# A change to a kernel

A Trainium2 kernel in Tile for eight cores. Each change is traced through the code before it is run; then its result is given, and at the end why.

## The inputs

From the reference program:

~~~python
kernel_name = 'mk_recurrent_d1_jaxref_r4_e6720c'
~~~

The reference program's inputs, by name, type and shape, before any split over the cores:

~~~text
L0_attn_x: bfloat16 [1, 2048, 512]
L0_attn_W_DQ: bfloat16 [128, 512]
L0_attn_W_UQ: bfloat16 [2048, 128]
L0_attn_W_QR: bfloat16 [1024, 128]
L0_attn_W_DKV: bfloat16 [128, 512]
L0_attn_W_UK: bfloat16 [2048, 128]
L0_attn_W_UV: bfloat16 [2048, 128]
L0_attn_W_KR: bfloat16 [64, 512]
L0_attn_W_O: bfloat16 [512, 2048]
L0_ffn_weight: bfloat16 [512, 512]
L0_ffn_lora_A: bfloat16 [8, 16, 512]
L0_ffn_lora_B: bfloat16 [8, 512, 16]
L0_ffn_router_w: bfloat16 [8, 512]
~~~

## The kernel

This version passes the check below.

~~~python
import math
import ml_dtypes
import numpy as np
import concourse.bass as bass
import concourse.tile as tile
from concourse import mybir
BF = mybir.dt.bfloat16
F32 = mybir.dt.float32
ALU = mybir.AluOpType
ACT = mybir.ActivationFunctionType
ENG = mybir.EngineType
GROUP = [list(range(8))]
D = 512
H = 16
NQ = 256
SCALE = 1.0 / math.sqrt(192.0)
CLIP = 80.0
PIECES = ((3, 0), (2, 0), (1, 0), (0, 1), (0, 0))
LIMITS = (math.exp(60.0), 1.0e5)
HI = math.exp(CLIP * SCALE)
LO = math.exp(-CLIP * SCALE)
def input_shard_spec():
    eight = ("core_a", "core_b", "hbm")
    return {
        "L0_attn_W_UQ": (eight, None),
        "L0_attn_W_UK": (eight, None),
        "L0_attn_W_QR": (eight, None),
        "L0_attn_W_UV": (eight, None),
        "L0_attn_W_O": (None, eight),
        "L0_ffn_weight": (eight, None),
    }
def _consts():
    bf = ml_dtypes.bfloat16
    ident = np.eye(128)
    p = np.zeros((64, 64))
    prot = np.zeros((64, 64))
    for j in range(32):
        p[2 * j, j] = 1
        p[2 * j + 1, 32 + j] = 1
        prot[2 * j + 1, j] = -1
        prot[2 * j, 32 + j] = 1
    perm2 = np.zeros((128, 256))
    for b in range(2):
        perm2[64 * b : 64 * b + 64, 64 * b : 64 * b + 64] = p
        perm2[64 * b : 64 * b + 64, 128 + 64 * b : 128 + 64 * b + 64] = prot
    permk = np.zeros((128, 128))
    permk[:64] = np.concatenate([p, prot], axis=1)
    fold = np.tile(np.eye(64), (2, 2))
    cb = np.concatenate([ident, perm2, permk, fold], axis=1).astype(bf)
    inv = 10000.0 ** (-np.arange(0, 64, 2, dtype=np.float32) / 64)
    f = inv[np.arange(128) % 32]
    cfk = np.zeros((8, 128, 256), np.float32)
    cfq = np.zeros((8, 128, 512), np.float32)
    cm = np.zeros((8, 128, 16), np.float32)
    for r in range(8):
        ang = (8 * np.arange(NQ) + r).astype(np.float32)[None, :] * f[:, None]
        cfq[r, :, :256] = np.cos(ang)
        cfq[r, :, 256:] = np.sin(ang)
        ang = (256 * r + np.arange(NQ)).astype(np.float32)[None, :] * f[:64, None]
        cfk[r] = np.concatenate([np.cos(ang), np.sin(ang)], axis=0)
        cm[r] = HI * ((8 * np.arange(16)[None, :] + r) >= np.arange(128)[:, None])
    return cb, cfk, cfq.astype(bf), cm.astype(bf)
def kernel(tc: tile.TileContext, ins: dict, outs: list) -> None:
    nc = tc.nc
    out = outs[0]
    a = {k.replace("L0_", ""): v[:] for k, v in ins.items()}
    cb_np, cfk_np, cfq_np, cm_np = _consts()
    cb_d = nc.inline_tensor(cb_np, name="cbt")
    cfk_d = nc.inline_tensor(cfk_np, name="cfkt")
    cfq_d = nc.inline_tensor(cfq_np, name="cfqt")
    cm_d = nc.inline_tensor(cm_np, name="cmt")
    pid = nc.sync.partition_id()
    with (
        tc.sbuf_pool(name="w", bufs=1) as w,
        tc.sbuf_pool(name="work", bufs=2) as wk,
        tc.psum_pool(name="ps", bufs=2) as ps,
    ):
        wall = w.tile([128, 8, 512], BF, name="wall")
        kc = w.tile([128, 8, NQ], BF, name="kc")
        kr = w.tile([128, 8, NQ], BF, name="kr")
        cn = w.tile([128, 8, NQ], BF, name="cn")
        wfall = w.tile([128, 8, 4, 64], BF, name="wfall")
        bm = w.tile([128, 8, 2, D], BF, name="bm")
        ytiles = [w.tile([128, 8, D], BF, name=f"yall{i}") for i in range(2)]
        ylast = w.tile([128, 8, D], BF, name="ylast")
        rows = lambda t0, t1: (t0[0:64], t0[64:128], t1[0:64], t1[64:96], t1[96:128])
        yall, ysafe = rows(*ytiles), rows(wall, ylast)
        flags = w.tile([16, 8, 32], BF, name="flags")
        with (
            tc.collective(
                replica_groups=GROUP,
                shared_outs=[t[:] for t in (wall, kc, kr, cn, wfall, bm, flags, *ytiles, ylast)],
                sems=17,
            ) as cc,
        ):
            sems = iter(cc.sems)
            yall, ysafe = (dict(zip(PIECES, y)) for y in (yall, ysafe))
            with tc.manual_schedule(engines={ENG.PE, ENG.Activation, ENG.DVE, ENG.Pool, ENG.SP}):
                flag, with_maxima = body(
                    tc, nc, cc, sems, a, out, w, wk, ps, pid,
                    (cb_d, cfk_d, cfq_d, cm_d), (wall, kc, kr, cn, wfall, bm, flags, yall, ysafe),
                )
            unsafe = nc.values_load(flag, min_val=0, max_val=1)
            with tc.If(unsafe != 0, preferred_fallthrough_block=False):
                with_maxima()
def body(tc, nc, cc, sems, a, out, w, wk, ps, pid, consts, shared):
    cb_d, cfk_d, cfq_d, cm_d = consts
    wall, kc, kr, cn, wfall, bm, flags, yall, ysafe = shared
    def send(dst, src, pattern, **sizes):
        sem = next(sems)
        inc = cc.remote_dma_broadcast_einops(dst, src, remote_sem=sem, repeat=pattern, sizes=sizes or None)
        return lambda: cc.wait_inc(sem, inc, acquire=[dst])
    def load(eng, shape, name, src, dtype=BF):
        t = w.tile(shape, dtype, name=name)
        eng.dma_start(out=t[:], in_=src)
        return t
    def mine(src):
        return src[bass.ds(pid, 1)][0]
    heads = lambda ap: ap.rearrange("(h p) c -> p h c", p=128)
    x = a["attn_x"][0]
    cb = load(nc.scalar, [128, 640], "cb", cb_d[:])
    wkr = load(nc.sync, [64, D], "wkr", a["attn_W_KR"])
    wuq = load(nc.scalar, [128, 2, 128], "wuq", heads(a["attn_W_UQ"]))
    wuk = load(nc.scalar, [128, 2, 128], "wuk", heads(a["attn_W_UK"]))
    wqr = load(nc.scalar, [128, 128], "wqr", a["attn_W_QR"])
    xk = w.tile([128, 2, D], BF, name="xk")
    xkv = x.rearrange("(r b p) d -> r b p d", b=2, r=8)
    for b in range(2):
        nc.sync.dma_start(out=xk[:, b, :], in_=xkv[bass.ds(pid, 1), b][0])
    xq = w.tile([128, 2, D], BF, name="xq")
    xqv = x.rearrange("(b p r) d -> r b p d", b=2, r=8)
    nc.sync.dma_start(out=xq[:, 1, :], in_=xqv[bass.ds(pid, 1), 1][0])
    wdkv = load(nc.sync, [128, D], "wdkv", a["attn_W_DKV"])
    cfk = load(nc.sync, [128, 256], "cfk", mine(cfk_d), F32)
    wdq = load(nc.sync, [128, D], "wdq", a["attn_W_DQ"])
    cfq = load(nc.sync, [128, 512], "cfq", mine(cfq_d))
    cm = load(nc.sync, [128, 16], "cm", mine(cm_d))
    nc.scalar.preload_act_table_set("natural_log_exp_and_others")
    ident = cb[:, 0:128]
    perm2 = cb[:, 128:384]
    permk = cb[0:64, 384:512]
    fold = cb[:, 512:640]
    ones = w.tile([128, 128], BF, name="ones")
    nc.gpsimd.memset(ones[:], 1.0)
    eps = w.tile([128, 1], F32, name="eps")
    nc.vector.memset(eps[:], 1e-5)
    def bank(dt=F32, tag="S"):
        return ps.tile([128, 512 if dt == F32 else 1024], dt, tag=tag, name=tag, bufs=dict(S=4, O=2, M=2)[tag])
    def small(dt=F32):
        return bank(dt)
    def misc(dt=F32):
        return bank(dt, "M")
    zero = w.tile([128, 256], BF, name="zero")
    nc.vector.memset(zero[:], 0.0)
    def warm(n):
        t = bank(tag="O")
        for _ in range(n):
            nc.tensor.matmul(t[:, 0:256], zero[:, 0:128], zero[:], start=True, stop=True)
    warm(12)
    flat = lambda t: t.rearrange("p a b -> p (a b)")
    wkrT = w.tile([128, 4, 128], BF, name="wkrT")
    t = small()
    for k in range(4):
        nc.tensor.matmul(
            t[:, 128 * k : 128 * k + 128], wkr[:, 128 * k : 128 * k + 128], permk, start=True, stop=True
        )
    nc.scalar.copy(out=flat(wkrT[:]), in_=t[:])
    wme = w.tile([128, 512], BF, name="wme")
    twme = small()
    for u in range(2):
        nc.tensor.matmul(
            twme[:, 128 * u : 128 * u + 128], wuq[:, u, :], wuk[:, u, :], start=True, stop=True
        )
    nc.tensor.matmul(twme[:, 256:512], wqr[:], perm2, start=True, stop=True)
    nc.scalar.copy(out=wme[:], in_=twme[:])
    got_w = send(wall[:], wme[:], "R p f -> S p R f")
    warm(4)
    wdkvT = w.tile([128, 4, 128], BF, name="wdkvT")
    tdkv = misc(BF)
    for k in range(4):
        nc.tensor.transpose(tdkv[:, 128 * k : 128 * k + 128], wdkv[:, 128 * k : 128 * k + 128], ident)
    class Norm:
        def __init__(self, xt, name):
            self.x = xt
            self.st = w.tile([128, 2, 6], F32, name="st" + name)
            self.mv = w.tile([128, 2, 2], F32, name="mv" + name)
            self.rs = w.tile([128, 2], F32, name="rs" + name)
            self.xn = w.tile([128, 2, D], BF, name="xn" + name)
            self.xT = w.tile([128, 4, NQ], BF, name="xT" + name)
        def stats(self, b):
            nc.vector.bn_stats(out=self.st[:, b, :], in_=self.x[:, b, :])
        def aggr(self, *bs):
            for b in bs:
                nc.vector.bn_aggr(out=self.mv[:, b, :], in_=self.st[:, b, :])
        def rstd(self, bs):
            nc.scalar.activation(out=self.rs[:, bs], in_=self.mv[:, bs, 1], func=ACT.Ln, bias=eps[:])
            nc.scalar.activation(out=self.rs[:, bs], in_=self.rs[:, bs], func=ACT.Exp, scale=-0.5)
        def apply(self, *bs):
            for b in bs:
                nc.vector.tensor_scalar(
                    self.xn[:, b, :], self.x[:, b, :], self.mv[:, b, 0:1], self.rs[:, b : b + 1],
                    ALU.subtract, ALU.mult,
                )
        def transpose(self, b, copy, t):
            for k in range(4):
                nc.tensor.transpose(
                    t[:, 128 * k : 128 * k + 128], self.xn[:, b, 128 * k : 128 * k + 128], ident
                )
            copy(
                out=self.xT[:, :, 128 * b : 128 * b + 128],
                in_=t[:, 0:512].rearrange("p (a b) -> p a b", a=4),
            )
    nk, nq = Norm(xk, "k"), Norm(xq, "q")
    for b in range(2):
        nk.stats(b)
        nk.aggr(b)
        nk.rstd(slice(b, b + 1))
    nc.scalar.copy(out=flat(wdkvT[:]), in_=tdkv[:, 0:512])
    warm(1)
    nk.apply(0, 1)
    nk.transpose(0, nc.vector.tensor_copy, small(BF))
    nk.transpose(1, nc.scalar.copy, small(BF))
    nq.stats(1)
    nq.aggr(1)
    nq.rstd(slice(1, 2))
    nq.apply(1)
    wdqT = w.tile([128, 4, 128], BF, name="wdqT")
    tdq = misc(BF)
    for k in range(4):
        nc.tensor.transpose(tdq[:, 128 * k : 128 * k + 128], wdq[:, 128 * k : 128 * k + 128], ident)
    warm(1)
    kc_me = w.tile([128, NQ], BF, name="kc_me")
    kr_me = w.tile([128, NQ], BF, name="kr_me")
    cn_me = w.tile([128, NQ], BF, name="cn_me")
    t = small()
    for k in range(4):
        nc.tensor.matmul(t[:, 0:NQ], wdkvT[:, k, :], nk.xT[:, k, :], start=k == 0, stop=k == 3)
    nc.scalar.copy(out=kc_me[:], in_=t[:, 0:NQ])
    got_kc = send(kc[:], kc_me[:], "R p f -> S p R f")
    t = small()
    for k in range(4):
        nc.tensor.matmul(t[:, 0:NQ], wkrT[:, k, :], nk.xT[:, k, :], start=k == 0, stop=k == 3)
    parts = wk.tile([128, NQ], BF, name="parts")
    nc.vector.tensor_tensor(parts[:], t[:, 0:NQ], cfk[:], ALU.mult)
    nc.scalar.copy(out=flat(wdqT[:]), in_=tdq[:, 0:512])
    nq.transpose(1, nc.vector.tensor_copy, small(BF))
    t = small()
    nc.tensor.matmul(t[:, 0:NQ], fold, parts[:], start=True, stop=True)
    nc.scalar.copy(out=kr_me[:], in_=t[:, 0:NQ])
    got_kr = send(kr[:], kr_me[:], "R p f -> S p R f")
    first_late = cc.last_trigger
    t = small(BF)
    for b in range(2):
        nc.tensor.transpose(t[:, 128 * b : 128 * b + 128], kc_me[:, 128 * b : 128 * b + 128], ident)
    nc.scalar.copy(out=cn_me[:], in_=t[:, 0:256])
    got_cn = send(cn[:], cn_me[:], "R p f -> S p R f")
    def follow(dma):
        tc.add_manual_dep(
            dma.ins, first_late.ins.name,
            mybir.DependencyInfo(mybir.DependencyClass.Sync, mybir.DependencyReason.DATA),
            reason="after the keys",
        )
    follow(nc.sync.dma_start(out=xq[:, 0, :], in_=xqv[bass.ds(pid, 1), 0][0]))
    wf = w.tile([64, D], BF, name="wf")
    follow(nc.sync.dma_start(out=wf[:], in_=a["ffn_weight"]))
    la = load(nc.sync, [128, D], "la", a["ffn_lora_A"].rearrange("e r d -> (e r) d"))
    rw = load(nc.sync, [8, D], "rw", a["ffn_router_w"])
    wo = load(nc.sync, [128, 4, 256], "wo", a["attn_W_O"].rearrange("(t p) c -> p t c", p=128))
    wuv = load(nc.sync, [128, 2, 128], "wuv", heads(a["attn_W_UV"]))
    lb = w.tile([128, 4, 8, 16], BF, name="lb")
    for k in range(4):
        nc.sync.dma_start(
            out=lb[:, k],
            in_=a["ffn_lora_B"][:, 128 * k : 128 * k + 128, :].rearrange("e p r -> p e r"),
        )
    xe = w.tile([128, 4, 256], BF, name="xe")
    xev = x.rearrange("(c q r) (h e) -> r h q c e", c=4, r=8, h=2)
    for h in range(2):
        nc.sync.dma_start(out=xe[64 * h : 64 * h + 64], in_=xev[bass.ds(pid, 1), h][0])
    xs = w.tile([128, 2, 128], BF, name="xs")
    xsv = x[0:512].rearrange("(v q r) (h e) -> r h q v e", v=2, r=8, h=4)
    for h in range(4):
        nc.sync.dma_start(out=xs[32 * h : 32 * h + 32], in_=xsv[bass.ds(pid, 1), h][0])
    xqT = nq.xT
    cq = w.tile([128, NQ], BF, name="cq")
    def q_latent(b, t):
        for k in range(4):
            nc.tensor.matmul(
                t[:, 0:128], wdqT[:, k, :], xqT[:, k, 128 * b : 128 * b + 128], start=k == 0, stop=k == 3
            )
        nc.vector.tensor_copy(out=cq[:, 128 * b : 128 * b + 128], in_=t[:, 0:128])
    q_latent(1, small())
    got_w()
    qc = w.tile([128, H, NQ], BF, name="qc")
    qr = w.tile([128, 8, NQ], BF, name="qr")
    def q_content(c, g, tile_=misc):
        cols = slice(64 * c, 64 * c + 64)
        t = tile_()
        for u in range(8):
            nc.tensor.matmul(
                t[:, 64 * u : 64 * u + 64], wall[:, u, 128 * g : 128 * g + 128], cq[:, cols],
                start=True, stop=True,
            )
        yield
        (nc.vector.tensor_copy if c < 2 or g and c < 3 else nc.scalar.copy)(
            out=qc[:, 8 * g : 8 * g + 8, cols], in_=t[:].rearrange("p (h q) -> p h q", q=64)
        )
    def q_rope(c, g, tile_=misc):
        cols = slice(64 * c, 64 * c + 64)
        t = tile_()[:].rearrange("p (v u q) -> p v u q", v=2, u=4)
        for v in range(2):
            for u in range(4):
                nc.tensor.matmul(
                    t[:, v, u], wall[:, 4 * g + u, 256 + 128 * v : 384 + 128 * v], cq[:, cols],
                    start=True, stop=True,
                )
        yield
        parts = wk.tile([128, 2, 4, 64], BF, name="qparts")
        for v in range(2):
            nc.vector.tensor_tensor(
                parts[:, v], t[:, v],
                cfq[:, 256 * v + 64 * c : 256 * v + 64 * c + 64].unsqueeze(1).to_broadcast([128, 4, 64]),
                ALU.mult,
            )
        nc.vector.tensor_tensor(qr[:, 4 * g : 4 * g + 4, cols], parts[:, 0], parts[:, 1], ALU.add)
    def q_turn():
        nq.stats(0)
        nq.aggr(0)
        yield
        nq.rstd(slice(0, 1))
        yield
        nq.apply(0)
        yield
    def q_late():
        nq.transpose(0, nc.vector.tensor_copy, misc(BF))
        yield
    def q_late2():
        q_latent(0, misc())
        yield
    def run(*tasks):
        for t in tasks:
            next(t)
        for t in tasks:
            next(t, None)
    for g in range(2):
        run(q_rope(3, g, lambda: bank(tag="O")), q_content(3, g, small))
    state = {}
    def share_ffn():
        wf_me = w.tile([128, 4, 64], BF, name="wf_me")
        t = misc(BF)
        for k in range(4):
            nc.tensor.transpose(
                t[:, 64 * k : 64 * k + 64], wf[:, 128 * k : 128 * k + 128], ident[0:64, 0:64]
            )
        yield
        nc.vector.tensor_copy(out=flat(wf_me[:]), in_=t[:, 0:256])
        state["wf"] = send(wfall[:], wf_me[:], "R p k f -> S p R k f")
    woT = w.tile([128, 2, D], BF, name="woT")
    b_me = w.tile([128, 2, D], BF, name="b_me")
    def turn_wo(u):
        t = misc(BF)
        for k in range(4):
            nc.tensor.transpose(t[:, 128 * k : 128 * k + 128], wo[:, k, 128 * u : 128 * u + 128], ident)
        yield
        nc.vector.tensor_copy(out=woT[:, u, :], in_=t[:, 0:512])
    def absorb_vo(u):
        t = misc()
        nc.tensor.matmul(t[:], wuv[:, u, :], woT[:, u, :], start=True, stop=True)
        yield
        nc.scalar.copy(out=b_me[:, u, :], in_=t[:])
        if u == 1:
            state["bm"] = send(bm[:], b_me[:], "R p v f -> S p R v f")
    laT = w.tile([128, 4, 136], BF, name="laT")
    lbT = w.tile([128, D], BF, name="lbT")
    axT = w.tile([128, 2, 128], BF, name="axT")
    gate = w.tile([128, 4, 256], F32, name="gate")
    def turn_a():
        t = misc(BF)
        for k in range(4):
            nc.tensor.transpose(t[:, 136 * k : 136 * k + 128], la[:, 128 * k : 128 * k + 128], ident)
            nc.tensor.transpose(
                t[:, 136 * k + 128 : 136 * k + 136], rw[:, 128 * k : 128 * k + 128], ident[0:8, 0:8]
            )
        yield
        nc.vector.tensor_copy(out=flat(laT[:]), in_=t[:, 0:544])
    def turn_b():
        t = misc(BF)
        for u in range(4):
            nc.tensor.transpose(
                t[:, 128 * u : 128 * u + 128], lb[:, u].rearrange("p e r -> p (e r)"), ident
            )
        yield
        nc.vector.tensor_copy(out=lbT[:], in_=t[:, 0:512])
    ax = w.tile([128, 2, 8, 16], BF, name="ax")
    def route():
        t = misc()[:, 0:272].rearrange("p (b f) -> p b f", b=2)
        for b in range(2):
            for k in range(4):
                nc.tensor.matmul(
                    t[:, b], xqT[:, k, 128 * b : 128 * b + 128], laT[:, k, :], start=k == 0, stop=k == 3
                )
        yield
        lg = wk.tile([128, 2, 8], F32, name="lg")
        nc.vector.tensor_copy(out=lg[:], in_=t[:, :, 128:136])
        axu = wk.tile([128, 2, 128], F32, name="axu")
        nc.scalar.copy(out=axu[:], in_=t[:, :, 0:128])
        top = wk.tile([128, 2, 8], F32, name="top")
        for b in range(2):
            nc.vector.max(out=top[:, b], in_=lg[:, b])
        dl = wk.tile([128, 2, 8], F32, name="dl")
        nc.vector.tensor_tensor(dl[:], lg[:], top[:, :, 0:1].to_broadcast([128, 2, 8]), ALU.subtract)
        pr = wk.tile([128, 2, 8], F32, name="pr")
        nc.scalar.activation(out=pr[:], in_=dl[:], func=ACT.Exp)
        two = wk.tile([128, 2, 8], F32, name="two")
        nc.vector.memset(two[:, :, 2:8], -3.0e38)
        nc.vector.tensor_copy(out=two[:, :, 0:2], in_=top[:, :, 0:2])
        rest = wk.tile([128, 2, 8], F32, name="rest")
        for b in range(2):
            nc.vector.match_replace(
                out=rest[:, b], in_to_replace=two[:, b], in_values=lg[:, b], imm_value=-3.0e38
            )
        keep = wk.tile([128, 2, 8], F32, name="keep")
        nc.vector.tensor_tensor(keep[:], lg[:], rest[:], ALU.not_equal)
        yield
        wd = wk.tile([128, 2, 8], F32, name="wd")
        nc.vector.tensor_tensor(wd[:], pr[:], keep[:], ALU.mult)
        sm = wk.tile([128, 2], F32, name="sm")
        nc.vector.reduce_sum(out=sm[:], in_=wd[:], axis=mybir.AxisListType.X)
        rc = wk.tile([128, 2], F32, name="rc")
        nc.vector.reciprocal(out=rc[:], in_=sm[:])
        for b in range(2):
            nc.vector.tensor_scalar(wd[:, b], wd[:, b], rc[:, b : b + 1], 2.0, ALU.mult, ALU.mult)
        for b in range(2):
            nc.vector.tensor_tensor(
                ax[:, b], axu[:, b].rearrange("p (e r) -> p e r", e=8),
                wd[:, b].unsqueeze(2).to_broadcast([128, 8, 16]), ALU.mult,
            )
    def route_end():
        t = misc(BF)
        for b in range(2):
            nc.tensor.transpose(
                t[:, 128 * b : 128 * b + 128], ax[:, b].rearrange("p e r -> p (e r)"), ident
            )
        yield
        nc.vector.tensor_copy(out=flat(axT[:]), in_=t[:, 0:256])
    def gate_of(b):
        if b == 1:
            state["wf"]()
        z = misc()
        for u in range(2):
            c = 2 * b + u
            if c:
                groups = [[(slice(64 * c, 64 * c + 64), 256 * u, 256, 64 * h, h) for h in range(2)]]
            else:
                groups = [
                    [(slice(32 * v, 32 * v + 32), 128 * v, 128, 32 * h, h) for h in range(4)] for v in range(2)
                ]
            for parts, k in [(parts, k) for parts in groups for k in range(5)]:
                for q, col, n, p, h in parts:
                    o = z[p : p + q.stop - q.start, col : col + n]
                    if k < 4:
                        rhs = wfall[:, n // 64 * h : n // 64 * h + n // 64, k, :]
                        nc.tensor.matmul(o, xqT[:, k, q], rhs, start=k == 0, stop=False)
                    else:
                        nc.tensor.matmul(
                            o, axT[:, b, q.start - 128 * b : q.stop - 128 * b], lbT[:, n * h : n * h + n],
                            start=False, stop=True,
                        )
        yield
        zc = wk.tile([128, 512], F32, name="zc")
        sg = wk.tile([128, 512], F32, name="sgate")
        nc.vector.tensor_scalar(zc[:], z[:], -80.0, None, ALU.max)
        yield
        nc.scalar.activation(out=sg[:], in_=zc[:], func=ACT.Exp, scale=-1.0)
        yield
        nc.scalar.activation(out=sg[:], in_=sg[:], func=ACT.Ln, bias=1.0)
        yield
        nc.scalar.activation(out=sg[:], in_=sg[:], func=ACT.Exp, scale=-1.0)
        nc.gpsimd.tensor_tensor(
            gate[:, 2 * b : 2 * b + 2, :], zc[:].rearrange("p (a b) -> p a b", a=2),
            sg[:].rearrange("p (a b) -> p a b", a=2), ALU.mult,
        )
    lo, hi = slice(0, 64), slice(64, 128)
    def blk(tile_, j, rows):
        return tile_[rows, j // 2, 128 * (j % 2) : 128 * (j % 2) + 128]
    def width(c, j):
        return 64 - 16 * max(0, j - 4 * c)
    def scores(pair):
        tiles = []
        for c, j in pair:
            wd = width(c, j)
            q = slice(64 * c + 64 - wd, 64 * c + 64)
            s = [bank(), bank()]
            for g in range(2):
                nc.tensor.matmul(
                    s[g][:, 0 : 8 * wd], blk(kc, j, slice(0, 128)), qc[:, 8 * g : 8 * g + 8, q],
                    start=True, stop=False,
                )
            tiles.append((c, j, wd, q, s))
        for c, j, wd, q, s in tiles:
            for g, rows in enumerate((lo, hi)):
                nc.tensor.matmul(
                    s[g][:, 0 : 8 * wd], blk(kr, j, rows), qr[rows, :, q], start=False, stop=True
                )
        return tiles
    def exps(c, j, wd, q, s):
        pt = wk.tile([128, 1024], BF, name="pt", bufs=6)
        for g in range(2):
            nc.scalar.activation(
                out=pt[:, 8 * wd * g : 8 * wd * g + 8 * wd], in_=s[g][:, 0 : 8 * wd], func=ACT.Exp, scale=SCALE
            )
        return pt
    def clip(p3, diagonal):
        if diagonal:
            nc.vector.scalar_tensor_tensor(
                out=p3[:, :, 0:16], in0=p3[:, :, 0:16], scalar=LO,
                in1=cm[:].unsqueeze(1).to_broadcast([128, p3.shape[1], 16]), op0=ALU.max, op1=ALU.min,
            )
            p3 = p3[:, :, 16:]
        if p3.shape[2]:
            nc.vector.tensor_scalar(p3, p3, HI, LO, ALU.min, ALU.max)
    def soft(c, j, wd, pt):
        p3 = pt[:, 0 : 16 * wd].rearrange("p (h q) -> p h q", h=H)
        clip(p3, j >= 4 * c)
        odd = j % 2
        key = ("acc", c, odd)
        if j < 2:
            state[key] = p3
        elif j < 4:
            first, state[key] = state[key], wk.tile([128, H, 64], BF, name=f"acc{odd}")
            (nc.gpsimd if odd else nc.vector).tensor_tensor(state[key][:], first, p3, ALU.add)
        else:
            acc = state[key][:, :, 64 - wd :]
            (nc.gpsimd if odd and j < 4 * c + 3 else nc.vector).tensor_tensor(acc, acc, p3, ALU.add)
        return p3
    def half_blocks(v):
        return [[(0, 32), (1, 32)], [(2, 32), (3, 16)]] if v else [[(0, 32), (1, 16)]]
    def half_scores(v):
        banks = []
        for blocks in half_blocks(v):
            pair = [bank(), bank()]
            for j, wd in blocks:
                q = slice(32 * v + 32 - wd, 32 * v + 32)
                for g in range(2):
                    o = pair[g][:, 256 * (j % 2) : 256 * (j % 2) + 8 * wd]
                    nc.tensor.matmul(
                        o, blk(kc, j, slice(0, 128)), qc[:, 8 * g : 8 * g + 8, q],
                        start=(j, wd) == blocks[0], stop=False,
                    )
            banks.append((blocks, pair))
        for blocks, pair in banks:
            for j, wd in blocks:
                q = slice(32 * v + 32 - wd, 32 * v + 32)
                for g, rows in enumerate((lo, hi)):
                    o = pair[g][:, 256 * (j % 2) : 256 * (j % 2) + 8 * wd]
                    nc.tensor.matmul(o, blk(kr, j, rows), qr[rows, :, q], start=False, stop=(j, wd) == blocks[1])
        return banks
    def half_soft(v, banks):
        out_ = []
        for blocks, pair in banks:
            pt = wk.tile([128, 2, 512], BF, name="pth", bufs=4)
            n = 256 + 8 * blocks[1][1]
            for g in range(2):
                nc.scalar.activation(out=pt[:, g, 0:n], in_=pair[g][:, 0:n], func=ACT.Exp, scale=SCALE)
            for j, wd in blocks:
                ps_ = []
                for g in range(2):
                    p3 = pt[:, g, 256 * (j % 2) : 256 * (j % 2) + 8 * wd].rearrange("p (h q) -> p h q", h=8)
                    clip(p3, j >= 2 * v)
                    ps_.append(p3)
                out_.append((j, wd, ps_))
        return out_
    def half_values(v, probs_):
        o = bank(tag="O")[:].rearrange("p (h q) -> p h q", q=32)
        l = misc()[:].rearrange("p (h q) -> p h q", q=32)
        n = len(probs_)
        for dst, sums in ((l, True), (o, False)):
            for g in range(2):
                for i, (j, wd, ps_) in enumerate(probs_):
                    nc.tensor.matmul(
                        dst[:, 8 * g : 8 * g + 8, 32 - wd :], ones[:] if sums else blk(cn, j, slice(0, 128)),
                        ps_[g], start=i == 0, stop=i == n - 1,
                    )
        return o, l
    def half_normalise(v, o, l):
        oT = wk.tile([128, H, 32], BF, name="oTh")
        rl = wk.tile([128, 512], F32, name="rl")[:].rearrange("p (h q) -> p h q", q=32)
        steps = [invert(rl[:, hs], l[:, hs]) for hs in (slice(0, 8), slice(8, 16))]
        for _ in range(2):
            for step in steps:
                next(step, None)
        for g in range(2):
            hs = slice(8 * g, 8 * g + 8)
            nc.vector.tensor_tensor(oT[:, hs], o[:, hs], rl[:, hs], ALU.mult)
        return oT
    def store(dst, y, row, parts):
        send(dst, y[:], "R (h p) f -> S p R (h f)", h=parts)()
        n = dst.shape[0]
        half = n // 2 if row == 512 else n
        put(dst[0:half], row)
        if waiting:
            put(*waiting.pop())
        if half < n:
            waiting.append((dst[half:n], row + 8 * half))
    waiting = []
    def put(src, row):
        n = 8 * src.shape[0]
        nc.sync.dma_start(out=out[0][row : row + n].rearrange("(q r) d -> q r d", r=8), in_=src)
    def half_project(v, oT, ys=yall):
        t = misc()
        for u in range(H):
            for h in range(4):
                nc.tensor.matmul(
                    t[32 * h : 32 * h + 32, 0:128], oT[:, u, :],
                    bm[:, u % 8, u // 8, 128 * h : 128 * h + 128], start=u == 0, stop=u == H - 1,
                )
        sg = wk.tile([128, 128], F32, name="sgh")
        nc.vector.tensor_tensor(sg[:], t[:, 0:128], gate[:, 0, 128 * v : 128 * v + 128], ALU.mult)
        y = wk.tile([128, 128], BF, name="yh")
        nc.vector.tensor_tensor(y[:], sg[:], xs[:, v, :], ALU.add)
        store(ys[0, v], y, 256 * v, 4)
    def values(c, j, p3):
        wd = width(c, j)
        if j == 0:
            state["o", c] = [
                bank(tag="O")[:].rearrange("p (h q) -> p h q", q=64) for _ in range(2)
            ]
        first, last = j == 0, j == 4 * c + 3
        o0, o1 = (o[:, :, 64 - wd :] for o in state["o", c])
        for g, o in enumerate((o0, o1)):
            nc.tensor.matmul(
                o, blk(cn, j, slice(0, 128)), p3[:, 8 * g : 8 * g + 8, :], start=first, stop=last
            )
    def release(c):
        osb = state["osb", c] = wk.tile([128, H, 64], F32, name="osb", bufs=1)
        for g in range(2):
            (nc.vector.tensor_copy if g else nc.scalar.copy)(out=osb[:, 8 * g : 8 * g + 8, :], in_=state["o", c][g])
    watch = w.tile([128, 2, 10], F32, name="watch")
    nc.vector.memset(watch[:], 0.0)
    turns = iter(range(10))
    def invert(dst, src):
        i = next(turns)
        nc.scalar.activation(out=dst, in_=src, func=ACT.Ln, accum_out=watch[:, 1, i : i + 1])
        yield
        nc.scalar.activation(out=dst, in_=dst, func=ACT.Exp, scale=-1.0, accum_out=watch[:, 0, i : i + 1])
    def combine(c):
        acc = state["acc", c, 0]
        nc.vector.tensor_tensor(acc[:], acc[:], state["acc", c, 1][:], ALU.add)
        state["oT", c] = wk.tile([128, H, 64], BF, name="oT", bufs=3)
    def normalise(c, g):
        hs = slice(8 * g, 8 * g + 8)
        l = misc()
        nc.tensor.matmul(
            l[:], ones[:], state["acc", c, 0][:, hs].rearrange("p h q -> p (h q)"), start=True, stop=True
        )
        yield
        rl = wk.tile([128, 512], F32, name="rl")
        for _ in invert(rl[:], l[:]):
            pass
        yield
        src = state["osb", c][:, hs] if ("osb", c) in state else state["o", c][g]
        nc.vector.tensor_tensor(
            state["oT", c][:, hs], src, rl[:].rearrange("p (h q) -> p h q", q=64), ALU.mult
        )
    def project(c, ys=yall):
        if c == 3 and ys is yall:
            state["bm"]()
        oT = state["oT", c]
        t = misc()
        for u in range(H):
            for h in range(2):
                nc.tensor.matmul(
                    t[64 * h : 64 * h + 64, 0:256], oT[:, u, :],
                    bm[:, u % 8, u // 8, 256 * h : 256 * h + 256], start=u == 0, stop=u == H - 1,
                )
        yield
        sg = wk.tile([128, 256], F32, name="sg")
        nc.vector.tensor_tensor(sg[:], t[:, 0:256], gate[:, c, :], ALU.mult)
        y = wk.tile([128, 256], BF, name="y")
        nc.vector.tensor_tensor(y[:], sg[:], xe[:, c, :], ALU.add)
        store(ys[c, 0], y, 512 * c, 2)
    def with_maxima():
        never = w.tile([128, 16], F32, name="never")
        nc.vector.tensor_scalar(never[:], cm[:], 0.0, -1.0e30, ALU.is_equal, ALU.mult)
        def clipped(c, j, g):
            wd = width(c, j)
            q = slice(64 * c + 64 - wd, 64 * c + 64)
            rows = (lo, hi)[g]
            s = bank()
            o = s[:, 0 : 8 * wd]
            nc.tensor.matmul(
                o, blk(kc, j, slice(0, 128)), qc[:, 8 * g : 8 * g + 8, q], start=True, stop=False
            )
            nc.tensor.matmul(o, blk(kr, j, rows), qr[rows, :, q], start=False, stop=True)
            sc = wk.tile([128, 512], F32, name="zc")[:].rearrange("p (h q) -> p h q", h=8)
            nc.vector.tensor_scalar(
                sc[:, :, 64 - wd :], o.rearrange("p (h q) -> p h q", h=8), CLIP, -CLIP, ALU.min, ALU.max
            )
            if j >= 4 * c:
                d = sc[:, :, 64 - wd : 80 - wd]
                nc.vector.tensor_tensor(d, d, never[:].unsqueeze(1).to_broadcast([128, 8, 16]), ALU.add)
            return sc[:, :, 64 - wd :], wd
        for c in (3, 2, 1, 0):
            oT = state["oT", c] = wk.tile([128, H, 64], BF, name="oT", bufs=3)
            for g in range(2):
                hs = slice(8 * g, 8 * g + 8)
                top = wk.tile([128, 2, 4, 64], BF, name="qparts")[:].rearrange("p v u q -> p (v u) q")
                nc.vector.memset(top, -1.0e30)
                for j in range(4 * c + 4):
                    sc, wd = clipped(c, j, g)
                    nc.vector.tensor_tensor(top[:, :, 64 - wd :], top[:, :, 64 - wd :], sc, ALU.max)
                t = misc(BF)
                for k in range(4):
                    nc.tensor.transpose(
                        t[:, 128 * k : 128 * k + 128], flat(top)[:, 128 * k : 128 * k + 128], ident
                    )
                rows = wk.tile([128, 4], F32, name="rowmax")
                nc.vector.reduce_max(
                    out=rows[:], in_=t[:, 0:512].rearrange("p (k n) -> p k n", k=4), axis=mybir.AxisListType.X
                )
                rep = wk.tile([128, 2, 512], BF, name="pth", bufs=4)[:, 0].rearrange("p (k n) -> p k n", k=4)
                nc.vector.tensor_copy(out=rep, in_=rows[:].unsqueeze(2).to_broadcast([128, 4, 128]))
                t = misc()
                for k in range(4):
                    nc.tensor.matmul(t[:, 128 * k : 128 * k + 128], rep[:, k, :], ident, start=True, stop=True)
                m = wk.tile([128, 512], F32, name="sgate")[:].rearrange("p (h q) -> p h q", h=8)
                nc.vector.tensor_copy(out=flat(m), in_=t[:])
                o = bank(tag="O")[:].rearrange("p (h q) -> p h q", q=64)
                l = misc()[:].rearrange("p (h q) -> p h q", q=64)
                for j in range(4 * c + 4):
                    sc, wd = clipped(c, j, g)
                    nc.vector.tensor_tensor(sc, sc, m[:, :, 64 - wd :], ALU.subtract)
                    p = wk.tile([128, 2, 512], BF, name="pth", bufs=4)[:, 0].rearrange("p (h q) -> p h q", h=8)
                    nc.scalar.activation(out=p[:, :, 64 - wd :], in_=sc, func=ACT.Exp, scale=SCALE)
                    for dst, lhs in ((o, blk(cn, j, slice(0, 128))), (l, ones[:])):
                        nc.tensor.matmul(
                            dst[:, :, 64 - wd :], lhs, p[:, :, 64 - wd :], start=j == 0, stop=j == 4 * c + 3
                        )
                rl = wk.tile([128, 512], F32, name="rl")[:].rearrange("p (h q) -> p h q", h=8)
                nc.scalar.activation(out=rl, in_=l, func=ACT.Ln)
                nc.scalar.activation(out=rl, in_=rl, func=ACT.Exp, scale=-1.0)
                nc.vector.tensor_tensor(oT[:, hs], o, rl, ALU.mult)
            if c:
                for _ in project(c, ysafe):
                    pass
            else:
                for v in (1, 0):
                    half_project(v, oT[:, :, 32 * v : 32 * v + 32], ysafe)
    got_kc()
    got_kr()
    got_cn()
    order = (3, 2, 1)
    pairs = [((c, j), (c, j + 1)) for c in order for j in range(0, 4 * c + 4, 2)]
    first_of = {c: next(i for i, p in enumerate(pairs) if p[0][0] == c) for c in order}
    n = len(pairs)
    work = [
        q_content(2, 0), q_rope(2, 0),
        q_content(2, 1), q_rope(2, 1),
        None, None,
        q_turn(), share_ffn(),
        turn_wo(0), turn_a(),
        turn_wo(1), q_late(),
        q_late2(), route(),
        absorb_vo(0), turn_b(),
        absorb_vo(1), q_rope(1, 0),
        route_end(), normalise(3, 0),
        normalise(3, 1), q_rope(1, 1),
        gate_of(1), q_content(1, 0),
        q_content(1, 1), gate_of(0),
        q_rope(0, 0), q_content(0, 0),
        q_content(0, 1), None,
        q_rope(0, 1), normalise(2, 0),
        normalise(2, 1), project(3),
        None, None,
    ]
    open_ = ([], [])
    def go_on(side):
        for t in reversed(list(open_[side])):
            if next(t, "end") == "end":
                open_[side].remove(t)
    def start_task(side):
        task = work.pop(0)
        if task is not None:
            next(task)
            open_[side].append(task)
    probs, done_v = {}, 0
    def values_until(m):
        nonlocal done_v
        while done_v < m:
            c, j = pairs[done_v][0]
            for u, p3 in zip(pairs[done_v], probs.pop(done_v)):
                values(*u, p3)
            done_v += 1
            if j == 4 * c + 2 and c > 1:
                release(c)
    for b in range(n):
        c = pairs[b][0][0]
        go_on(1)
        t0, t1 = scores(pairs[b])
        start_task(0)
        pt0 = exps(*t0)
        p0 = soft(*t0[:3], pt0)
        pt1 = exps(*t1)
        p1 = soft(*t1[:3], pt1)
        go_on(0)
        probs[b] = (p0, p1)
        values_until(b)
        if c < 3 and b == first_of[c]:
            combine(c + 1)
        start_task(1)
    def finish(*tasks):
        for t in tasks:
            for _ in t:
                pass
    assert not work
    finish(*open_[0], *open_[1])
    s1 = half_scores(1)
    values_until(n)
    pr2 = project(2)
    next(pr2)
    combine(1)
    e0, e1 = (normalise(1, g) for g in range(2))
    next(e0)
    p1 = half_soft(1, s1)
    finish(pr2)
    next(e0)
    s0 = half_scores(0)
    next(e1)
    next(e1)
    finish(e0, e1)
    ol1 = half_values(1, p1)
    p0 = half_soft(0, s0)
    t1 = half_normalise(1, *ol1)
    pr1 = project(1)
    next(pr1)
    ol0 = half_values(0, p0)
    finish(pr1)
    t0 = half_normalise(0, *ol0)
    far = w.tile([128, 2], F32, name="far")
    nc.vector.reduce_max(out=far[:], in_=watch[:], axis=mybir.AxisListType.X)
    flag_me = w.tile([16, 32], BF, name="flag_me")
    for i, limit in enumerate(LIMITS):
        nc.vector.tensor_scalar(
            flag_me[:, 16 * i : 16 * i + 16], far[0:16, i : i + 1].to_broadcast([16, 16]), limit, None, ALU.is_gt
        )
    got_flags = send(flags[:], flag_me[:], "R p f -> S p R f")
    half_project(1, t1)
    half_project(0, t0)
    got_flags()
    flag = w.tile([1, 1], mybir.dt.int32, name="flag")
    anyone = w.tile([1, 1], F32, name="anyone")
    nc.vector.reduce_max(out=anyone[:], in_=flags[0:1], axis=mybir.AxisListType.XY)
    nc.vector.tensor_copy(out=flag[:], in_=anyone[:])
    return flag[0:1, 0:1], with_maxima
~~~

## The check

Each version is built for the chip and then run in the instruction-level simulator with its race detector on. The run must end, and the outputs must be finite and agree with the reference within bounds. A version can fail by a data race, a semaphore race, a deadlock, NaN or inf, wrong values, a read of memory that it has not written, or a refusal by the build. The simulator fills memory that was never written with NaN and refuses most reads of bytes that still belong to an earlier tile. Tile gives a tile its slot at its first write; tiles of one tag take their slots in the order in which the code first writes them, while other ready work may be reordered; a deadlock over slots is found when the kernel is built.

## Change 1, to the kernel above

~~~diff
--- before.py
+++ after.py
@@ -485,23 +485,36 @@
         return tile_[rows, j // 2, 128 * (j % 2) : 128 * (j % 2) + 128]
     def width(c, j):
         return 64 - 16 * max(0, j - 4 * c)
-    def scores(pair):
+    def crossed(dsts, weights, data, start, stop):
+        for turn in range(2):
+            for rows, g in ((lo, turn), (hi, 1 - turn)):
+                nc.tensor.matmul(
+                    dsts[g], weights[rows], data[g][rows], start=start and not turn, stop=stop and bool(turn)
+                )
+    def scores(pair, narrow):
         tiles = []
-        for c, j in pair:
+        def rope(c, j, wd, q, s):
+            for g, rows in enumerate((lo, hi)):
+                nc.tensor.matmul(
+                    s[g][:, 0 : 8 * wd], blk(kr, j, rows), qr[rows, :, q], start=False, stop=True
+                )
+        for i, (c, j) in enumerate(pair):
             wd = width(c, j)
             q = slice(64 * c + 64 - wd, 64 * c + 64)
             s = [bank(), bank()]
-            for g in range(2):
-                nc.tensor.matmul(
-                    s[g][:, 0 : 8 * wd], blk(kc, j, slice(0, 128)), qc[:, 8 * g : 8 * g + 8, q],
-                    start=True, stop=False,
-                )
             tiles.append((c, j, wd, q, s))
-        for c, j, wd, q, s in tiles:
-            for g, rows in enumerate((lo, hi)):
-                nc.tensor.matmul(
-                    s[g][:, 0 : 8 * wd], blk(kr, j, rows), qr[rows, :, q], start=False, stop=True
-                )
+            dsts = [s[g][:, 0 : 8 * wd] for g in range(2)]
+            data = [qc[:, 8 * g : 8 * g + 8, q] for g in range(2)]
+            if narrow:
+                crossed(dsts, blk(kc, j, slice(0, 128)), data, True, False)
+                rope(*tiles[i])
+            else:
+                for g in range(2):
+                    nc.tensor.matmul(dsts[g], blk(kc, j, slice(0, 128)), data[g], start=True, stop=False)
+                start_task(i)
+        if not narrow:
+            for t in tiles:
+                rope(*t)
         return tiles
     def exps(c, j, wd, q, s):
         pt = wk.tile([128, 1024], BF, name="pt", bufs=6)
@@ -619,18 +632,20 @@
         y = wk.tile([128, 128], BF, name="yh")
         nc.vector.tensor_tensor(y[:], sg[:], xs[:, v, :], ALU.add)
         store(ys[0, v], y, 256 * v, 4)
-    def values(c, j, p3):
+    def values(c, j, p3, narrow):
         wd = width(c, j)
         if j == 0:
             state["o", c] = [
                 bank(tag="O")[:].rearrange("p (h q) -> p h q", q=64) for _ in range(2)
             ]
         first, last = j == 0, j == 4 * c + 3
-        o0, o1 = (o[:, :, 64 - wd :] for o in state["o", c])
-        for g, o in enumerate((o0, o1)):
-            nc.tensor.matmul(
-                o, blk(cn, j, slice(0, 128)), p3[:, 8 * g : 8 * g + 8, :], start=first, stop=last
-            )
+        dsts = [o[:, :, 64 - wd :] for o in state["o", c]]
+        data = [p3[:, 8 * g : 8 * g + 8, :] for g in range(2)]
+        if narrow:
+            crossed(dsts, blk(cn, j, slice(0, 128)), data, first, last)
+        else:
+            for g in range(2):
+                nc.tensor.matmul(dsts[g], blk(cn, j, slice(0, 128)), data[g], start=first, stop=last)
     def release(c):
         osb = state["osb", c] = wk.tile([128, H, 64], F32, name="osb", bufs=1)
         for g in range(2):
@@ -784,30 +799,33 @@
             next(task)
             open_[side].append(task)
     probs, done_v = {}, 0
-    def values_until(m):
+    def values_until(m, narrow=False):
         nonlocal done_v
         while done_v < m:
             c, j = pairs[done_v][0]
             for u, p3 in zip(pairs[done_v], probs.pop(done_v)):
-                values(*u, p3)
+                values(*u, p3, narrow)
             done_v += 1
             if j == 4 * c + 2 and c > 1:
                 release(c)
     for b in range(n):
         c = pairs[b][0][0]
         go_on(1)
-        t0, t1 = scores(pairs[b])
-        start_task(0)
+        narrow = b % 2 == 0
+        t0, t1 = scores(pairs[b], narrow)
+        if narrow:
+            start_task(0)
         pt0 = exps(*t0)
         p0 = soft(*t0[:3], pt0)
         pt1 = exps(*t1)
         p1 = soft(*t1[:3], pt1)
         go_on(0)
         probs[b] = (p0, p1)
-        values_until(b)
+        values_until(b, not narrow)
         if c < 3 and b == first_of[c]:
             combine(c + 1)
-        start_task(1)
+        if narrow:
+            start_task(1)
     def finish(*tasks):
         for t in tasks:
             for _ in t:
~~~

### Trace

1. Hunks in order.
- `crossed` is new: four matmuls of 64 contraction rows each, onto `dsts[0]` and `dsts[1]`, weights and data sliced by `lo`/`hi`.
- `scores` gains `narrow`. When true, it uses `crossed` and then `rope` per tile (tag S, 4 slots). When false, it keeps the full matmuls and calls `start_task(i)` after each tile's content matmuls.
- `values` gains `narrow`; its dsts are the two O banks, with weights from `cn`.
- `values_until` passes `narrow`, default False. The main loop sets `narrow = b % 2 == 0`, moves both task starts on odd trips, and gives `values_until` the opposite flag.

2. Names and shapes. `start_task` is defined later in `body`, but before the loop calls `scores`, so the closure finds it. `values` is called only from `values_until`, and `scores` only from the loop. `blk(kc, j, slice(0, 128))` is [128, 128], so `weights[lo]` is [64, 128] at partition 0 and `weights[hi]` is [64, 128] at partition 64. `data[g][rows]` is [64, 8, wd] on the same partitions. Stationary and moving operands therefore share a start partition of 0 or 64, both legal row positions. The output is 8·wd ≤ 512 fp32, one bank.

3. Does the arithmetic still sum to the full contraction? Turn 0 writes lo of g=0 to `dsts[0]` and hi of g=1 to `dsts[1]`. Turn 1 writes lo of g=1 to `dsts[1]` and hi of g=0 to `dsts[0]`. Each destination gets both halves. `start` is on turn 0 only and `stop` on turn 1 only, once per destination. `rope` then adds with `start=False`. In `values`, `first` and `last` pass through the same way. In program order the sums are right.

4. Task order and dependencies. `work` holds 36 entries for n = 8 + 6 + 4 = 18 trips, two per trip in either mode, so `assert not work` holds. The tasks that move are those of odd trips.
- b=5: `q_late` transposes `nq.xn` of block 0. `q_turn` starts at b=3, runs `rstd` in `go_on(0)` of b=3 and `apply` in that of b=4, so the write is issued first.
- b=7: `absorb_vo(0)` needs `woT[:, 0]`, copied in b=4.
- b=9: `route_end` needs `ax`, finished by `go_on(1)` of b=8. `normalise(3, 0)` needs `combine(3)`, run in b=8 since `first_of[2]` is 8, and `osb`, released by `values_until(8)` in b=8.
- b=11: `gate_of(1)` needs `axT` (b=9) and `lbT` (b=8).
- b=15: `normalise(2, 0)` needs `combine(2)`, run at b=14.
Every producer is emitted earlier.

5. Could the M slots deadlock under the fixed schedule? On an odd trip, two M tiles can be first written before `go_on(0)`. `go_on(1)` at the top has already issued the reader of the previous side-1 tile: `route`'s copies, `q_rope`'s multiplies, `gate_of`'s `tensor_scalar`. The preceding `go_on(0)` issued the side-0 reader. At most two M tiles are open, and the tag has two slots. The new task calls claim no S or O tile. On S, a pair still claims four banks, read by `exps` in the same trip. The slot question closes.

6. Next, the order of matmuls against row tiles. Before the change, content matmuls used all 128 rows, and `rope` put lo on `s[0]` and hi on `s[1]`. No bank received lo and hi pieces side by side. Trip b=0 is narrow, pair (3,0),(3,1), wd = 64. The PE queue for the first tile now reads:
 - M1: lo → s[0], start
 - M2: hi → s[1], start
 - M3: lo → s[1]
 - M4: hi → s[0], `stop=False`
 - M5: lo → s[0] (`rope`, g=0)
 - M6: hi → s[1] (`rope`, g=1)

7. Can M4 and M5 write `s[0]` at once? M4 uses rows 64-127 and M5 rows 0-63. The Trainium skill's TensorE page describes row-tiled matmuls as concurrent, with starts about 4 ns apart and LDWEIGHTS pulled ahead when row groups differ. M5 waits for its rows only on M3, not on M4. N = 512 keeps M4 streaming for about 213 ns warm, so the two overlap, both writing all 128 partitions of one bank with accumulation. M2 and M3 are a similar pair on `s[1]`: M3's rows free when M1 ends, a few ns before M2 does.

8. Does in-order completion of matmuls close this? It orders starts and ends, but an end a few ns after another still leaves most of both streams overlapped. The Trainium skill's PSUM page says different row tiles cannot access one bank at the same time, that software must keep them apart, and that two such writes into one bank × quadrant raise `PSUM_COLLISION`, or give silently wrong sums at 1-2 columns per matmul. Here the columns number 128 to 512, well above that.

9. Is there a wait between them? No other engine touches `s[0]` between M4 and M5: the first reader is the activation in `exps`, after `rope`. Nothing is emitted between `crossed(dsts, blk(kc, ...), data, True, False)` and `rope(*tiles[i])`. Tile leaves two TensorE accesses to one bank to queue order alone, which is not sufficient across row tiles. `tc.manual_schedule` adds no line that orders them. The question stays open as a fault.

10. The same in `values`. Trip b=1 calls `values_until(1, True)`, so pair 0 is narrow: for j=0, lo→o0, hi→o1, lo→o1, hi→o0; then for j=1, lo→o0 directly after. Again adjacent hi and lo matmuls share a bank without a wait. This repeats on every odd trip, while the scores case recurs on every even one, down to b=16 with pair (1,4),(1,5), wd = 64 and 48.

11. Other row-sliced spots. `half_scores` keeps lo on `pair[0]` and hi on `pair[1]`, preceded by full-row matmuls, so rows in common order them. `half_project` and `project` use column tiles on disjoint partitions. In `turn_a`, the transpose of `rw` (8 rows) shares its rows with those of `la`. These do not create a lo/hi pair on one bank.

12. Weighing. Tasks, slots, flags and shapes hold, and no semaphore changes. In-order arithmetic would give right values, so a check that took PE writes as strictly serial would let the version through; that is the main chance of a pass. What the printed lines show is unordered concurrent writes by two row tiles into one PSUM bank, first at M2/M3 and most plainly at M4/M5 in trip 0. The forecast is a PSUM bank conflict, reported as a data race, before any wrong number reaches an output.

Verdict before the run: it fails with a data race (chance of passing: 20 in 100).

### Result

The version failed with a data race.

~~~text
concourse.bass_interp.WorkerRaceCondition: Worker process crashed during simulation: 1 (exit code 1), 2 (exit code 1), 3 (exit code 1), 4 (exit code 1), 6 (exit code 1), 7 (exit code 1), 8 (exit code 1)
Worker 1 raised bass_rust.PsumBankConflict: PSUM bank conflict (core 0): PE WRITE(S_364) and the earlier PE WRITE(S_364) both use PSUM bank 5, partitions 0-31, and nothing orders them: the earlier instruction is PE instruction #188 and engine PE is only synchronized with PE instructions through #184. PSUM collision: two Tensor Engine matmuls from different row tiles (stationary operands at SBUF partitions 64 and 0, tiling mode 64x128) write the same PSUM bank quadrant (partitions 0-127 and 0-127) without ordering. The PE array runs different row tiles of one tiling mode concurrently; on trn2 t [cut]
Prior Instruction I-366 :  PE Matmult wait:S[Activation_88]>=16 out=[dt.float32@S_364_set:[[512, 128], [1, 512]]] in=[dt.bfloat16@qc_303_set+264384:[[4096, 64], [256, 8], [1, 64]], dt.bfloat16@kc_106_set+131072:[[2048, 64], [1, 128]]] start_tensor_calc=True stop_tensor_calc=False tile_size=(64, 128) tile_position=(64, 0) ldweights=False  layer=timed_kernel
Current Instruction I-367 :  PE Matmult out=[dt.float32@S_364_set:[[512, 128], [1, 512]]] in=[dt.bfloat16@qc_303_set+2240:[[4096, 64], [256, 8], [1, 64]], dt.bfloat16@kc_106_set:[[2048, 64], [1, 128]]] start_tensor_calc=False stop_tensor_calc=False tile_size=(64, 128) tile_position=(0, 0) ldweights=False  layer=timed_kernel
Prior Instruction Traceback:
File "kernel.py", line 99, in kernel
flag, with_maxima = body(
File "kernel.py", line 815, in body
t0, t1 = scores(pairs[b], narrow)
File "kernel.py", line 509, in scores
crossed(dsts, blk(kc, j, slice(0, 128)), data, True, False)
~~~

## Trying a fix

Step 7 found it. I-366 is M2 (rows 64-127, start True) and I-367 is M3 (rows 0-63) of trip 0, both on S_364, `s[1]`. PE is synchronized through #184, short of #188. M4/M5 and consecutive `crossed` calls in `values` need the same completion waits.

~~~diff
--- before.py
+++ after.py
@@ -486,17 +486,28 @@
     def width(c, j):
         return 64 - 16 * max(0, j - 4 * c)
+    def behind(mm):
+        tc.add_manual_dep(
+            mm.ins, state["crossed"].ins.name,
+            mybir.DependencyInfo(mybir.DependencyClass.Sync, mybir.DependencyReason.DATA),
+            reason="row tiles share a bank",
+        )
     def crossed(dsts, weights, data, start, stop):
         for turn in range(2):
             for rows, g in ((lo, turn), (hi, 1 - turn)):
-                nc.tensor.matmul(
+                mm = nc.tensor.matmul(
                     dsts[g], weights[rows], data[g][rows], start=start and not turn, stop=stop and bool(turn)
                 )
+                if rows is lo and "crossed" in state:
+                    behind(mm)
+                state["crossed"] = mm
     def scores(pair, narrow):
         tiles = []
         def rope(c, j, wd, q, s):
             for g, rows in enumerate((lo, hi)):
-                nc.tensor.matmul(
+                mm = nc.tensor.matmul(
                     s[g][:, 0 : 8 * wd], blk(kr, j, rows), qr[rows, :, q], start=False, stop=True
                 )
+                if narrow and g == 0:
+                    behind(mm)
         for i, (c, j) in enumerate(pair):
             wd = width(c, j)
~~~

M3 waits for M2, M5 for M4, and each later `crossed` call for the preceding call's last matmul, so no bank switches row tile unordered; the two matmuls inside a turn still use separate banks. No tile or space is added, and every wait looks backwards. The main risk is that a Sync dependency from PE to PE is reduced to queue order. Full-row matmuls following narrow ones on the O banks are a smaller risk. Chance of passing: 72 in 100.

The patched version failed with a data race.

~~~text
concourse.bass_interp.WorkerRaceCondition: Worker process crashed during simulation: 1 (exit code 1), 2 (exit code 1), 3 (exit code 1), 4 (exit code 1), 5 (exit code 1), 6 (exit code 1), 7 (exit code 1), 8 (exit code 1)
Worker 1 raised bass_rust.PsumBankConflict: PSUM bank conflict (core 0): PE WRITE(S_364) and the earlier PE WRITE(S_364) both use PSUM bank 5, partitions 0-31, and nothing orders them: the earlier instruction is PE instruction #188 and engine PE is only synchronized with PE instructions through #184. PSUM collision: two Tensor Engine matmuls from different row tiles (stationary operands at SBUF partitions 64 and 0, tiling mode 64x128) write the same PSUM bank quadrant (partitions 0-127 and 0-127) without ordering. The PE array runs different row tiles of one tiling mode concurrently; on trn2 t [cut]
[cut]
~~~

### A second try, on top of the first

The run shows that the cause was right and the patch fell short. The message again has #188 (SBUF partition 64) before a write from partition 0 on S_364 in bank 5, with PE synchronized only through #184. These are still M2 and M3 of trip 0, so the edge that `behind` declares from one PE matmul to another gave no completion wait, likely because Tile treats its own queue as order enough. The instruction printout is cut. The repair can supply a semaphore through another engine: a small DVE `memset` after each turn waits for that turn's last matmul, and the next row-0 matmul waits for the `memset`. Placing it in `crossed` covers M3, M5 in `rope`, and the step from one key block to the next in `values`.

~~~diff
--- before.py
+++ after.py
@@ -486,7 +486,8 @@
     def width(c, j):
         return 64 - 16 * max(0, j - 4 * c)
-    def behind(mm):
+    tick = w.tile([1, 1], F32, name="tick")
+    def behind(later, earlier):
         tc.add_manual_dep(
-            mm.ins, state["crossed"].ins.name,
+            later.ins, earlier.ins.name,
             mybir.DependencyInfo(mybir.DependencyClass.Sync, mybir.DependencyReason.DATA),
             reason="row tiles share a bank",
@@ -499,6 +500,8 @@
                 )
                 if rows is lo and "crossed" in state:
-                    behind(mm)
-                state["crossed"] = mm
+                    behind(mm, state["crossed"])
+                if rows is hi:
+                    state["crossed"] = nc.vector.memset(tick[:], 0.0)
+                    behind(state["crossed"], mm)
     def scores(pair, narrow):
         tiles = []
@@ -509,5 +512,5 @@
                 )
                 if narrow and g == 0:
-                    behind(mm)
+                    behind(mm, state["crossed"])
         for i, (c, j) in enumerate(pair):
             wd = width(c, j)
~~~

Each edge now crosses engines, as the one in `follow` does, so PE must wait for DVE and DVE for PE; M4 is then also behind M1, and M6 behind M3. Every edge points backwards in program order, so the in-order queues cannot form a cycle. The new tile is one fp32 value. What remains is whether manual edges between compute engines yield semaphores, and a later fault that this one hid. Chance of passing: 80 in 100.

The patched version passed the check.

The pass confirms that edges through DVE order the row tiles; nothing was run on a chip. The patch cures the fault and keeps `crossed`, `narrow` and the moved tasks, giving up overlap across turns. It orders somewhat more than needed: a `crossed` call on fresh banks also waits for the preceding call's `memset`, and PE waits for DVE work queued ahead of each one. No run tested the waits in `rope` or `values` alone.

## Why change 1 failed

The rule, given by the message and by the Trainium skill's PSUM page, is that different row tiles of one tiling mode run concurrently and may not write one bank together; software must order them. Before the change, content matmuls spanned all 128 rows and `rope` kept lo on `s[0]` and hi on `s[1]`. A chip is harmed too: the PSUM page measures error 1004 at 4 or more columns, and here there are 512.

The trace in hindsight. Steps 6 to 9 decided it. Step 8 is false in "Here the columns number 128 to 512". Only even pairs go through `crossed`, in `scores` and in `values` alike, so wd is 64 or 48 and the columns number 384 or 512; the conclusion stands. Its words "most of both streams overlapped" are also too strong: M3 waits for the rows of M1, and M5 for those of M3, so by step 7's own timing each pair overlaps for only a few ns, and M4/M5 is no plainer a case than M2/M3. A short overlap that nothing orders is still the fault. The result settles the doubt in step 12 whether the check treats PE writes as strictly serial: it does not. The `values` hazard of step 10 was never reported, since both failing runs stopped at the earlier pair; the patched version carries waits there and passed. The slot closure of step 5 is borne out: the changed version was built and reached the simulator. The first try adds that an explicit Sync edge between two PE matmuls left the same message standing.

To carry over. When a matmul's contraction is split into row halves, list the row tile and PSUM bank of the TensorE instructions, not only of neighbouring ones: two different row tiles of one tiling mode writing one bank in the same quadrant need more than queue order, and a manual edge from PE to PE did not supply it here.
